# A change to a kernel

A Trainium2 kernel in raw Bass. Each change is traced through the code before it is run; then its result is given, and at the end why.

## The inputs

From the reference program:

~~~python
kernel_name = 'mk_conv_seq_d2_conv_nhwc64_f43b41'
~~~

The reference program's inputs, by name, type and shape:

~~~text
x: float32 [8, 64, 64, 64]
L0_conv_wf: float32 [64, 8]
L0_conv_bf: float32 [8]
L0_conv_wg: float32 [64, 8]
L0_conv_bg: float32 [8]
L0_conv_wh: float32 [64, 64]
L0_conv_bh: float32 [64]
L0_conv_gamma: float32 []
L1_conv_Wq: float32 [64, 64]
L1_conv_bq: float32 [64]
L1_conv_Wk: float32 [64, 64]
L1_conv_bk: float32 [64]
L1_conv_Wv: float32 [64, 64]
L1_conv_bv: float32 [64]
L1_conv_gamma: float32 [1]
~~~

## The kernel

This version passes the check below. Parts that the changes do not touch are left out, as marked.

~~~python
from contextlib import ExitStack
import concourse.bass as bass
from concourse import mybir
F32 = mybir.dt.float32
F16 = mybir.dt.float16
BF16 = mybir.dt.bfloat16
I32 = mybir.dt.int32
ALU = mybir.AluOpType
ACT = mybir.ActivationFunctionType
AX_X = mybir.AxisListType.X
ds = bass.ds
P = 128
BANK = 512
EXPONENT_BITS = 0x7F800000
HALF_TOP = 14
def attention_pair_kernel(nc, x, wf, bf, wg, bg, wh, bh, gamma0, wq, bq, wk, bk, wv, bv, gamma1, out):
    B, H, W, C = x.shape
    N = H * W
    CK = wf.shape[1]
    T = N // P
    C1 = C + 1
    CH = 2 * BANK
    NCH = N // CH
    BPC = CH // P
    KS = 4 * CK
    KM = KS + 2
    HIGH = 2 * KS
    KX = HIGH + KS + 1
    UP = 12
    MAX_UP = 15
    GFW = 2 * CK
    PW = GFW + C
    PAIRS = BPC // 2
    RT = T // BPC
    ATN = N // BANK
    ATS = T * ATN
    U0 = 8
# ... lines 38 to 51 stand in the diff
    SQ = CH // SUMS
    GROUP = 4
    ADDS = T // GROUP * (GROUP - 1) - 1
    TILES = BPC * ATN
    UNITS = 2 * NCH
# ... lines 57 to 63 left out
    with ExitStack() as ctx:
        def sb(name, shape, dt):
            return ctx.enter_context(nc.sbuf_tensor(name, shape, dt))
        def sem(name):
            return ctx.enter_context(nc.semaphore(name))
        score_banks = ctx.enter_context(nc.psum_tensor("score_banks", [P, 4, BANK], F32))
        sum_banks = ctx.enter_context(nc.psum_tensor("sum_banks", [P, 4, BANK], F32))
# ... lines 71 to 75 left out
        b0 = sb("b0", [P, PW], F32)
# ... lines 77 to 96 left out
        ident = sb("ident", [P, P], F32)
        ident_h = sb("ident_h", [P, P], F16)
        ones_h = sb("ones_h", [P, 1], F16)
        ones_w = sb("ones_w", [P, P // SUMS], F32)
        credit = sb("credit", [P, 14], F32)
        proj = sb("proj", [P, 2, T, PW], F32)
        fg_high = sb("fg_high", [P, T, 2, CK], F16)
        fg_low = sb("fg_low", [P, T, 2, CK], F16)
# ... lines 105 to 111 left out
        g_stack = sb("g_stack", [P, T, P], F16)
        f_stack = sb("f_stack", [P, T, P], F16)
        c_stack = sb("c_stack", [P, 2, BPC, KM], F16)
        g_tr = sb("g_tr", [P, 2, N], F16)
# ... lines 116 to 125 stand in the diff
        k_high = sb("k_high", [P, N], F16)
        k_low = sb("k_low", [P, N], F16)
        v1 = sb("v1", [P, T, C], F32)
# ... lines 129 to 143 left out
        w_in, x_loaded, y_stored = sem("w_in"), sem("x_loaded"), sem("y_stored")
        ident_zero, stack_zero, ident_f, ident_ready, const_ready = sem("ident_zero"), sem("stack_zero"), sem("ident_f"), sem("ident_ready"), sem("const_ready")
        w_ready = sem("w_ready")
        xt_ps, xt_dve = sem("xt_ps"), sem("xt_dve")
        pj_ps, pj_act = sem("pj_ps"), sem("pj_act")
        high_ready, low_ready, g_stacked, f_stacked = sem("high_ready"), sem("low_ready"), sem("g_stacked"), sem("f_stacked")
        pool_go = sem("pool_go")
# ... lines 151 to 156 stand in the diff
        x_abs_ready, bound_ps, w1s_ready = sem("x_abs_ready"), sem("bound_ps"), sem("w1s_ready")
        coef_ps, coef_sb = sem("coef_ps"), sem("coef_sb")
        v1_ps, v1_sb, v1_biased, h_biased = sem("v1_ps"), sem("v1_sb"), sem("v1_biased"), sem("h_biased")
        qk_ps, high_done, low_done = sem("qk_ps"), sem("high_done"), sem("low_done")
        k_copied = [sem(f"k_copied_{j}") for j in range(NCH)]
        s_ready, bias_ready, exp1_done, pv1_done = sem("s_ready"), sem("bias_ready"), sem("exp1_done"), sem("pv1_done")
        row_ready, chunk_w_ready = sem("row_ready"), sem("chunk_w_ready")
# ... lines 164 to 169 stand in the diff
        o_dve, o_ps = sem("o_dve"), sem("o_ps")
        block = ctx.enter_context(nc.Block())
        N_W = 25
# ... lines 173 to 178 left out
        pair_a, pair_b = score_banks[:, 0:2, :], score_banks[:, 2:4, :]
        pair_c, pair_d = sum_banks[:, 2:4, :], sum_banks[:, 0:2, :]
# ... lines 181 to 190 left out
        def _(sp):
            def load(image):
                sp.dma_start(x_in[:, :, :], x_t[image]).then_inc(x_loaded, 16)
# ... lines 194 to 208 left out
            sp.dma_start(b1v[:, :], bv.partition_broadcast(P)).then_inc(w_in, 16)
            sp.dma_start(hb_raw[:, :], bh.unsqueeze(1)).then_inc(w_in, 16)
            sp.dma_start(gammas[:, 0:1], gamma0.partition_broadcast(P)).then_inc(w_in, 16)
            sp.dma_start(gammas[:, 1:2], gamma1.partition_broadcast(P)).then_inc(w_in, 16)
            sp.wait_ge(xt_ps, RT)
            load(1 % B)
            sp.wait_ge(xt_ps, 2 * RT)
            load(2 % B)
            with sp.Fori(0, B) as image:
# ... lines 218 to 229 stand in the diff
            sp.wait_ge(y_stored, 16 * (NCH * B + FREE))
        @block.gpsimd
        def _(pool):
            nc.gpsimd.memset(ident[:], 0.0).then_inc(ident_zero, 1)
# ... lines 234 to 237 left out
            nc.gpsimd.tensor_copy(ident_h[:], ident[:]).then_inc(ident_ready, 1)
            nc.gpsimd.memset(g_stack[:], 0.0).then_inc(const_ready, 1)
            nc.gpsimd.memset(f_stack[:], 0.0).then_inc(stack_zero, 1)
            nc.gpsimd.memset(c_stack[:], 0.0).then_inc(const_ready, 1)
            pool.wait_ge(stack_zero, 1)
            nc.gpsimd.memset(f_stack[:, :, KS:KM], 2.0 ** MAX_UP).then_inc(const_ready, 1)
            nc.gpsimd.memset(ones_w[:], 1.0).then_inc(const_ready, 1)
            nc.gpsimd.memset(ones_h[:], 1.0).then_inc(const_ready, 1)
            nc.gpsimd.memset(credit[:, 0:1], 0.0).then_inc(exp0_done, FREE_ST)
            nc.gpsimd.memset(credit[:, 1:2], 0.0).then_inc(a_used, FREE_A)
            nc.gpsimd.memset(credit[:, 2:3], 0.0).then_inc(pv0_done, FREE_E0)
# ... lines 249 to 287 stand in the diff
                if i == 0:
                    return
                pool.wait_ge(exp0_done, step + 1 + FREE_ST)
                if i == 1:
                    pool.wait_ge(pv0_done, (image * NCH + max(q - 1, 0)) * T + FREE_E0)
                    nc.gpsimd.tensor_tensor(acc, e_whole[:, 0, :], e_whole[:, 1, :], ALU.add).then_inc(e_added, 1)
                    return
# ... lines 295 to 312 stand in the diff
                for k in range(PAIRS):
                    t = r * BPC + 2 * k
                    mm = nc.tensor.transpose(bank[:, k * P:(k + 1) * P],
                                             x_in[:, t:t + 2, :].rearrange("p a c -> p (a c)"), ident[:, :])
                mm.then_inc(xt_ps, 1)
            def project0(par, r, pair):
                for k in range(PAIRS):
                    cols = slice((r * PAIRS + k) * P, (r * PAIRS + k + 1) * P)
                    for a in range(2):
                        rows = slice(a * C, (a + 1) * C)
                        mm = nc.tensor.matmul(pair[:, a, k * P:k * P + PW], x_tr[par][rows, cols], w0[rows, :],
                                              start=True, stop=True)
                mm.then_inc(pj_ps, 1)
            def project_v(half, pair):
                for k in range(T // 4):
                    cols = slice((half * (T // 4) + k) * P, (half * (T // 4) + k + 1) * P)
                    for a in range(2):
                        rows = slice(a * C, (a + 1) * C)
                        mm = nc.tensor.matmul(pair[:, a, k * C:(k + 1) * C], mid_tr[rows, cols], w1v[rows, :],
                                              start=True, stop=True)
                mm.then_inc(v1_ps, 1)
            def project_qk(par, r, pair):
                for a in range(2):
                    rows = slice(a * C, (a + 1) * C)
                    mm = nc.tensor.matmul(pair[:, a, :], w1s[rows, par, :], mid_tr[rows, r * BANK:(r + 1) * BANK],
# ... lines 338 to 343 left out
            def turn_stack(n, bank):
                src = f_stack if n % 2 == 0 else g_stack
                out = bank.bitcast(F16)
                for k in range(BPC):
                    block_of = k if n % 2 == 0 else 2 * (k % PAIRS) + k // PAIRS
                    mm = nc.tensor.transpose(out[:, k * P:(k + 1) * P], src[:, (n // 2) * BPC + block_of, :], ident_h[:, :])
                mm.then_inc(unit_ps, 1)
            def max_pass_tiles(ahead, blk, js, banks=2):
                image, par, q = ahead
                for j in js:
                    pe.wait_ge(a_used, image * ATS + q * TILES + blk * ATN + j + 1 + FREE_A - banks)
                    nc.tensor.matmul(sum_banks[:, (2 + j % banks) % 4, :],
                                     g_tr[HIGH:KX, par, q * CH + blk * P:q * CH + (blk + 1) * P],
                                     f_tr[HIGH:KX, par, j * BANK:(j + 1) * BANK], start=True, stop=True).then_inc(a_ready, 1)
            def max_rows(image, q):
                step = image * NCH * T + q * T + MROW_AT
                pe.wait_ge(max_split, image * NCH + q + 1)
                pe.wait_ge(exp0_done, step - 1 + 1 + FREE_ST)
                half = 2 * ((MROW_AT + 1) % 2)
                for k in range(BPC):
                    mm = nc.tensor.matmul(score_banks[0:KM, half + k // 4, (k % 4) * P:(k % 4 + 1) * P],
                                          c_stack[:, (q + 1) % 2, k, :], ident_h[:, :], start=True, stop=True)
                mm.then_inc(mrow_ps, 1)
            def first_max_rows():
                pe.wait_ge(a_used, TILES + EARLY * ATN + FREE_A)
                pe.wait_ge(max_split, 1)
                for k in range(BPC):
                    mm = nc.tensor.matmul(score_banks[0:KM, k // 4, (k % 4) * P:(k % 4 + 1) * P],
                                          c_stack[:, 0, k, :], ident_h[:, :], start=True, stop=True)
                mm.then_inc(mrow_ps, 1)
            def scores0(image, par, q, i, ahead=None, blk=None, js=()):
                pe.wait_ge(exp0_done, image * NCH * T + q * T + i + 1)
                for h in range(2):
                    mm = nc.tensor.matmul(score_banks[:, 2 * (i % 2) + h, :], f_tr[0:KM, par, i * P:(i + 1) * P],
                                          g_tr[0:KM, par, q * CH + h * BANK:q * CH + (h + 1) * BANK],
                                          start=True, stop=True)
                    if h == 1:
                        mm.then_inc(st_ready, 1)
                    if js:
                        max_pass_tiles(ahead, blk, js[h:h + 1])
            def values0(image, par, q, i):
# ... lines 385 to 390 stand in the diff
                                          skip_group_check=True)
                if i == T - 1:
                    mm.then_inc(v0_full, 1)
                    return
                if on_pool(i):
                    mm.then_inc(pv0_done, 1)
                    return
                if i == GROUP - 1:
                    pe.wait_ge(mid_ready, image * NCH + q + FREE)
                sum_of(e_whole[:, i % U0, :], i == GROUP - 1, False).then_inc(pv0_done, 1)
            def last_sums0(image, q):
                sum_of(e_whole[:, (T - 1) % U0, :], False, False)
                pe.wait_ge(e_added, (image * NCH + q + 1) * ADDS)
                sum_of(e_sum[:, q % 2, :], False, True).then_inc(pv0_done, 1)
            def sum_of(terms, first, final):
                for c in range(SUMS):
                    rows = slice(c * (P // SUMS), (c + 1) * (P // SUMS))
# ... lines 408 to 420 stand in the diff
                return (image, par, q) if q < NCH else (image + 1, 1 - par, q - NCH)
# ... lines 422 to 435 stand in the diff
                    if i < LAST:
                        scores0(image, par, q, i, after(image, par, q + 1), EARLY + i // 4, tiles)
                    else:
                        scores0(image, par, q, i, after(image, par, q + 2), (i - LAST) // 4, tiles)
                    if i == MROW_AT:
                        max_rows(image, q)
                    if q == 0 or i > CATCH_AT:
                        if i >= LAG0:
                            values0(image, par, q, i - LAG0)
                    elif i < LAG0:
                        values0(image, par, q - 1, T - LAG0 + i)
                    elif i == LAG0:
# ... lines 448 to 453 stand in the diff
                            values0(image, par, q, i - LAG0)
            def scores1(image, i, k, u):
                pe.wait_ge(bias_ready, image * STEPS1 + k + 1)
                for h in range(2):
                    col = (u % NCH) * CH + h * BANK
                    bank = score_banks[:, 2 * (u % 2) + h, :]
                    for k_part in (k_high, k_low):
                        for c in range(2):
                            mm = nc.tensor.matmul(bank[c * C:(c + 1) * C, :], q_split[:, query_col(i) + c * C:query_col(i) + (c + 1) * C],
                                                  k_part[:, col:col + BANK], start=k_part is k_high, stop=k_part is k_low,
                                                  skip_group_check=True)
                mm.then_inc(s_ready, 1)
            def values1(image, t, u):
# ... lines 467 to 470 left out
                pe.wait_ge(exp1_done, image * STEPS1 + t * U1 + u + 1)
                for half in range(2):
                    mm = nc.tensor.matmul(sum_banks[half * C:(half + 1) * C, j, :],
                                          v_scaled[:, u // NCH, j, :], half_of_chunk(u, half),
# ... lines 475 to 481 stand in the diff
                                                 ident[:, :])
                    mm.then_inc(o_ps, 1)
# ... lines 484 to 529 left out
            pe.wait_ge(unit_sb, 2 * UNITS)
            first_max_rows()
            def image_steps(image, par):
                for q in range(NCH):
                    chunk0(image, par, q)
                ahead, last = image + 2, NCH - 1
                pe.wait_ge(a_used, ((image + 1) * NCH + 1) * TILES + EARLY * ATN + FREE_A)
                pe.wait_ge(w1s_ready, image + 1)
# ... lines 538 to 551 stand in the diff
                        pe.wait_ge(mid_ready, image * NCH + 4 + FREE)
                        project_qk(par, 3, pair_d)
# ... lines 554 to 556 left out
                    elif u == 2:
                        pe.wait_ge(x_loaded, 16 * (ahead + 1))
                        pe.wait_ge(low_done, 2 * (image * NCH + 4))
# ... lines 560 to 568 left out
                    elif u == 5:
                        pe.wait_ge(xt_dve, ahead * RT + 4)
                        project0(par, 1, pair_c)
                        pe.wait_ge(pj_act, ahead * RT + 1)
                        project0(par, 2, pair_d)
                    elif u == 6:
                        pe.wait_ge(pj_act, ahead * RT + 2)
# ... lines 576 to 586 stand in the diff
                            pe.wait_ge(pj_act, ahead * RT + 3)
                        if t == 1 and u == 1:
                            pe.wait_ge(pj_act, ahead * RT + 4)
                        if not first or u >= LAG1:
# ... lines 591 to 595 left out
                pe.wait_ge(f_stacked, (ahead + 1) * 4)
                pe.wait_ge(g_stacked, (ahead + 1) * 4)
                for n in range(4):
                    pe.wait_ge(bias_ready, (image + 1) * STEPS1 - (1 if n < 2 else 0) + FREE_S1)
                    turn_stack(n, score_banks[:, n, :])
                pe.wait_ge(unit_sb, ahead * UNITS + 1)
# ... lines 602 to 609 stand in the diff
            with pe.Fori(0, B // 2) as two:
                for par in range(2):
                    image_steps(two * 2 + par, par)
        @block.scalar
        def _(act):
            def max_rows(chunk, place, bank):
                act.wait_ge(mrow_ps, chunk + 1)
                nc.scalar.copy(g_cols[KS:KM, place * CH:(place + 1) * CH].rearrange("p (a n) -> p a n", a=2),
                               score_banks[KS:KM, bank:bank + 2, :]).then_inc(mrow_sb, 1)
            def copy_values0(image, q):
# ... lines 620 to 625 stand in the diff
                    if i == MROW_AT:
                        max_rows(image * NCH + q + 1, (par * NCH + q + 1) % (2 * NCH), 2 * ((i + 1) % 2))
                    act.wait_ge(st_ready, step + 1)
                    act.wait_ge(pv0_done, step + 1)
# ... lines 630 to 633 left out
                    nc.scalar.activation(e_whole[:, i % U0, :].rearrange("p (a n) -> p a n", a=2),
                                         score_banks[:, 2 * (i % 2):2 * (i % 2) + 2, :],
                                         ACT.Exp, bias=no_bias[:, 0:1], scale=down0[:, par:par + 1]
# ... lines 637 to 642 stand in the diff
                               pair_cols(pair)[:, :, :, 0:PW]).then_inc(pj_act, 1)
            def projected_v(image, half, pair):
                act.wait_ge(v1_ps, 2 * image + half + 1)
                nc.scalar.copy(v1[:, half * (T // 2):(half + 1) * (T // 2), :].rearrange("p (k a) c -> p a k c", a=2),
                               pair.rearrange("p a (k c) -> p a k c", c=C)).then_inc(v1_sb, 1)
# ... lines 648 to 653 left out
            def k_first(image, par, r, pair):
                high(image, par, r, pair, k_high, slice(C, P))
            def turned_unit(image, n, bank, par):
                act.wait_ge(unit_ps, image * UNITS + n + 1)
                dst = f_tr if n % 2 == 0 else g_tr
# ... lines 659 to 663 left out
            for image in range(2):
                for n in range(UNITS):
                    turned_unit(image, n, score_banks[:, n % 4, :], image)
            max_rows(0, 0, 0)
            def image_steps(image, par):
# ... lines 669 to 684 stand in the diff
                        act.wait_ge(bias_ready, step + 1 + FREE_S1)
                        nc.scalar.activation(e_whole[:, u, :], e_whole[:, u, :], ACT.Exp, bias=exp_bias[:, u:u + 1],
# ... lines 687 to 700 left out
                for n in range(4):
                    turned_unit(ahead, n, score_banks[:, n, :], par)
# ... lines 703 to 710 stand in the diff
                for par in range(2):
                    image_steps(two * 2 + par, par)
        @block.vector
        def _(dve):
            class Chain:
# ... lines 716 to 719 left out
                def link(self, ins):
                    self.count(ins)
                    self.wait()
                def wait(self):
                    dve.wait_ge(dve_step, self.base + self.n)
            chain = Chain()
            nc.vector.memset(bound_in[C:C1, :], 1.0).then_inc(const_ready, 1)
            def weights():
# ... lines 728 to 740 left out
                nc.vector.tensor_copy(mid_t[:, :], sum_banks[0:C, 0, 0:P]).then_inc(coef_sb, 1)
                dve.wait_ge(coef_ps, 2)
# ... lines 743 to 752 stand in the diff
                nc.vector.tensor_copy(x_tr[par][:, r * BANK:(r + 1) * BANK], bank).then_inc(xt_dve, 1)
            def scan_x(image, par):
                dve.wait_ge(xt_dve, (image + 1) * RT)
# ... lines 756 to 759 left out
                nc.vector.reduce_max(x_abs[:, :], x_abs2[:, :], AX_X).then_inc(x_abs_ready, 1)
            def scales(image, par, bank):
# ... lines 762 to 770 left out
                nc.vector.tensor_scalar(w1s[:, par, :], w1[:, :], up[:, 0:1], None, ALU.mult).then_inc(w1s_ready, 1)
            def block_max(chunk, blk, js, banks=2):
                for j in js:
                    dve.wait_ge(a_ready, chunk * TILES + blk * ATN + j + 1)
# ... lines 775 to 782 stand in the diff
                    tiles = range(2 * (i % 4), 2 * (i % 4) + 2)
                    if i < LAST:
# ... lines 785 to 803 stand in the diff
                cols = slice(q * BANK, (q + 1) * BANK)
                chain.link(nc.vector.tensor_tensor(sum_banks[:, 1, :], sum_banks[:, 1, :], v_sb[:, :], ALU.mult))
                nc.vector.tensor_tensor(mid_tr[:, cols], sum_banks[:, 1, :], x_tr[par][:, cols], ALU.add
                                        ).then_inc(mid_ready, 1)
            def rebase(value):
                chain.base, chain.n = value, 0
            def low(image, par, r, pair, dst, high_part, rows, out_rows, n):
                dve.wait_ge(high_done, 2 * (image * NCH + r) + n + 1)
                nc.vector.scalar_tensor_tensor(chunk_of(dst[out_rows, :], r), pair[rows, :, :],
# ... lines 813 to 821 stand in the diff
                dve.wait_ge(pj_act, (image + 1) * RT)
                chain.link(nc.vector.tensor_tensor(fg_of(par), fg_of(par), b0[:, 0:GFW].unsqueeze(1)
                                                   .to_broadcast([P, T, GFW]), ALU.add))
# ... lines 825 to 866 left out
            dve.wait_ge(f_stacked, 4)
            dve.wait_ge(g_stacked, 4)
            fg_scales(1)
            fg_scaled(1, 1)
            fg_high_part(1, 1)
# ... lines 872 to 878 stand in the diff
            def image_steps(image, par):
                start = image * PER_IMAGE + START
# ... lines 881 to 895 stand in the diff
                    chain.link(nc.vector.tensor_tensor_reduce(
                        out=part_scr[:, :], in0=part_sum[:, par, :], in1=chunk_w[:, par, :], scale=1.0, scalar=0.0,
                        op0=ALU.mult, op1=ALU.add, accum_out=row_sum1[:, par:par + 1]))
                    chain.link(nc.vector.reciprocal(inv_sum1[:, par:par + 1], row_sum1[:, par:par + 1]))
                    chain.count(nc.vector.tensor_scalar(norm_w[:, par, :], chunk_w[:, par, :], inv_sum1[:, par:par + 1],
                                                       None, ALU.mult))
                def weigh_values(i, par):
                    chain.wait()
# ... lines 904 to 909 left out
                def steps1(t, first, n=0):
                    for u in range(U1):
# ... lines 912 to 914 left out
                        dve.wait_ge(pv1_done, k + 1)
                        nc.vector.tensor_scalar(e_whole[:, u, :], score_banks[:, 2 * (u % 2):2 * (u % 2) + 2, :]
                                                .rearrange("p a n -> p (a n)"), neg_down[:, par:par + 1], None, ALU.mult, ALU.min,
                                                accum_out=exp_bias[:, u:u + 1]).then_inc(bias_ready, 1)
                        if j == NCH - 1:
                            dve.wait_ge(bias_ready, k + 1 + FREE_S1)
# ... lines 921 to 928 stand in the diff
                        if n == 1 and u == 0:
                            fg_bias(image + 2, par)
# ... lines 931 to 948 left out
                with dve.Fori(5, T // 2) as t:
                    rebase(start + L0 + LINK_PIECES + t * (2 * LINK_BLOCK) - LINK_W)
                    steps1(t, False)
                    assert chain.n == 2 * LINK_BLOCK
                rebase(start + PER_IMAGE - LINK_W - LINK_BOUND)
                scan_x(image + 2, par)
# ... lines 955 to 968 stand in the diff
                for par in range(2):
                    image_steps(two * 2 + par, par)
# ... lines 971 to 988 left out
~~~

## The check

Each version is built for the chip and then run in the instruction-level simulator with its race detector on. The run must end, and the outputs must be finite and agree with the reference within bounds. A version can fail by a data race, a semaphore race, a deadlock, NaN or inf, wrong values, a read of memory that it has not written, or a refusal by the build. The simulator fills memory that was never written with NaN and refuses most reads of bytes that still belong to an earlier tile. The race detector takes semaphore waits and drains, with what follows from them, as order. Queue order serves between TensorE's matmuls and transposes, except in the row-tile case below; on another engine it does not order a compute instruction's write after an earlier compute instruction's read, whatever the distance. It also counts as data races, when nothing orders them, two engines on one PSUM bank and 32-partition quadrant, reads included; two matmuls from different row tiles of one tiling mode into one bank and quadrant; and two Pool instructions in which different Q7 cores both read or both write the same 16 partitions, the cores being counted from each operand's start partition. A wait on an engine's compute instruction covers its earlier compute instructions. Most reads of SBUF or PSUM bytes last written under another tensor's name are refused, padding included.

## Change 1, to the kernel above

~~~diff
--- before.py
+++ after.py
@@ -38,14 +38,17 @@
     U1 = 2 * NCH
     LAG0 = 4
     LAG1 = 7
+    STACK_AT, H_PARTS = 7, 8
+    BACK = (2, 3, 0, 1)
     STEPS0, STEPS1 = NCH * T, T * NCH
     FREE_ST, FREE_A, FREE_E0, FREE_S1, FREE_E1 = 2, 4, U0, 2, U1
-    FREE = 1
+    FREE, FREE_Y = 1, 3
     EARLY = U0 // 4
     LAST = T - U0
     MROW_AT = LAST + 2
-    SPREAD_AT = 5
-    FINISH_AT = 6
+    PICK_AT = 5
+    SPREAD_AT = 6
+    FINISH_AT = 7
     CATCH_AT = 8
     DELAY = 1
     SUMS = 4
@@ -116,10 +119,11 @@
         f_tr = sb("f_tr", [P, 2, N], F16)
         tile_max = sb("tile_max", [P, BPC, ATN], F32)
         row_max0 = sb("row_max0", [P, BPC], F32)
-        max_rest = sb("max_rest", [P, BPC], F32)
+        c_whole = sb("c_whole", [P, BPC], F32)
         v_sb = sb("v_sb", [P, BANK], F32)
         e_sum = sb("e_sum", [P, 2, CH], F32)
-        inv_d = sb("inv_d", [P, SQ], F32)
+        d_sb = sb("d_sb", [P, SQ], F32)
+        inv_sum0 = sb("inv_sum0", [P, BPC], F32)
         e_whole = sb("e_whole", [P, U1, CH], F32)
         o_tr = sb("o_tr", [P, NCH, BANK], F32)
         q_split = sb("q_split", [P, N], F16)
@@ -151,6 +155,7 @@
         fg_abs_ready, fg_top_ready = sem("fg_abs_ready"), sem("fg_top_ready")
         unit_ps, unit_sb = sem("unit_ps"), sem("unit_sb")
         a_ready, a_used = sem("a_ready"), sem("a_used")
+        row_max_ready, c_high_ready = sem("row_max_ready"), sem("c_high_ready")
         max_split, mrow_ps, mrow_sb = sem("max_split"), sem("mrow_ps"), sem("mrow_sb")
         st_ready, exp0_done, pv0_done = sem("st_ready"), sem("exp0_done"), sem("pv0_done")
         mid_ready = sem("mid_ready")
@@ -164,6 +169,7 @@
         y_act, y_dve = sem("y_act"), sem("y_dve")
         dve_step = sem("dve_step")
         h_weighted, v0_full, v0_copied = sem("h_weighted"), sem("v0_full"), sem("v0_copied")
+        d_copied, sums_picked = sem("d_copied"), sem("sums_picked")
         inv_ready, inv_spread = sem("inv_ready"), sem("inv_spread")
         e_added = sem("e_added")
         v_scaled_ready = sem("v_scaled_ready")
@@ -218,12 +224,13 @@
                 for j in range(NCH):
                     cols = slice(j * CH, (j + 1) * CH)
                     for part, done in ((k_high, high_done), (k_low, low_done)):
-                        sp.wait_ge(done, 2 * (image * NCH + j + 1))
+                        sp.wait_ge(done, 2 * (image * NCH + j) + 1)
                         sp.dma_start(part[0:C, cols], part[C:P, cols]).then_inc(k_copied[j], 16)
+                following = (image + 3) % B
                 sp.wait_ge(xt_ps, (image + 3) * RT)
-                load((image + 3) % B)
+                load(following)
                 for j in range(NCH):
-                    sp.wait_ge(y_act if j % 2 == 0 else y_dve, image * (NCH // 2) + j // 2 + 1 + FREE)
+                    sp.wait_ge(y_act if j < 2 else y_dve, image * (NCH // 2) + j % 2 + 1 + (FREE_Y if j < 2 else FREE))
                     sp.dma_start(out_t[image, :, j * BPC:(j + 1) * BPC, :],
                                  y_out[:, j * BPC:(j + 1) * BPC, :]).then_inc(y_stored, 16)
             sp.wait_ge(x_loaded, (3 + B) * 16)
@@ -249,39 +256,75 @@
             nc.gpsimd.memset(credit[:, 3:4], 0.0).then_inc(bias_ready, FREE_S1)
             nc.gpsimd.memset(credit[:, 4:5], 0.0).then_inc(pv1_done, FREE_E1)
             nc.gpsimd.memset(no_bias[:], 0.0).then_inc(const_ready, 1)
-            for n, (free, by) in enumerate(((y_act, FREE), (y_dve, FREE), (mid_ready, FREE), (y_stored, 16 * FREE),
+            for n, (free, by) in enumerate(((y_act, FREE_Y), (y_dve, FREE), (mid_ready, FREE), (y_stored, 16 * FREE),
                                                (v0_copied, FREE))):
                 nc.gpsimd.memset(credit[:, 8 + n:9 + n], 0.0).then_inc(free, by)
             pool.wait_ge(const_ready, N_CONST)
             pool.wait_ge(h_weighted, 2)
-            def stack(image, after_units=True):
+            def split_max(chunk, place):
+                pool.wait_ge(row_max_ready, chunk + 1)
+                c_high, c_low = c_stack[:, place % 2, :, KS], c_stack[:, place % 2, :, KS + 1]
+                pool.sem_inc(pool_go, 1)
+                nc.gpsimd.tensor_scalar(c_high, row_max0[:, :], -2.0 ** -MAX_UP, None, ALU.mult).then_inc(c_high_ready, 1)
+                nc.gpsimd.tensor_scalar(c_whole[:, :], row_max0[:, :], -2.0 ** -MAX_UP, None, ALU.mult
+                                        ).then_inc(c_high_ready, 1)
+                pool.wait_ge(c_high_ready, 2 * (chunk + 1))
+                nc.gpsimd.tensor_tensor(c_low, c_whole[:, :], c_high, ALU.subtract).then_inc(max_split, 1)
+            def top_of_all(image):
                 pool.wait_ge(fg_abs_ready, image + 1)
                 pool.sem_inc(pool_go, 1)
                 nc.gpsimd.partition_all_reduce(fg_top[:, :], fg_abs[:, :], P,
                                                bass.bass_isa.ReduceOp.max).then_inc(fg_top_ready, 1)
-                one = ones_h[:, :].unsqueeze(2).unsqueeze(3).to_broadcast([P, T, 2, CK])
-                for half, (part, ready) in enumerate(((fg_high, high_ready), (fg_low, low_ready))):
+            one = ones_h[:, :].unsqueeze(2).unsqueeze(3).to_broadcast([P, T, 2, CK])
+            def stack_f(half, second):
+                src = (fg_high, fg_low)[half][:, :, 1, :].unsqueeze(2).to_broadcast([P, T, 2, CK])
+                col = 2 * CK * half + HIGH * second
+                dst = f_stack[:, :, col:col + 2 * CK].rearrange("p t (r c) -> p t r c", r=2)
+                nc.gpsimd.tensor_tensor(dst, src, one, ALU.mult).then_inc(f_stacked, 1)
+            def stack_g(half, second):
+                src = (fg_high, fg_low)[half][:, :, 0, :].unsqueeze(2).to_broadcast([P, T, 2, CK])
+                col = HIGH * second
+                dst = g_stack[:, :, col:col + KS].rearrange("p t (r a c) -> p t r a c", r=2, a=2)[:, :, :, half, :]
+                nc.gpsimd.tensor_tensor(dst, src, one, ALU.mult).then_inc(g_stacked, 1)
+            def stack(image):
+                top_of_all(image)
+                for half, ready in enumerate((high_ready, low_ready)):
                     pool.wait_ge(ready, image + 1)
-                    if after_units and half == 0:
+                    if image > 0 and half == 0:
                         pool.wait_ge(unit_ps, image * UNITS)
-                    src = part[:, :, 1, :].unsqueeze(2).to_broadcast([P, T, 2, CK])
-                    for col in (2 * CK * half, HIGH + 2 * CK * half):
-                        dst = f_stack[:, :, col:col + 2 * CK].rearrange("p t (r c) -> p t r c", r=2)
-                        nc.gpsimd.tensor_tensor(dst, src, one, ALU.mult).then_inc(f_stacked, 1)
-                    src = part[:, :, 0, :].unsqueeze(2).to_broadcast([P, T, 2, CK])
-                    for col in (0, HIGH):
-                        dst = g_stack[:, :, col:col + KS].rearrange("p t (r a c) -> p t r a c", r=2, a=2)[:, :, :, half, :]
-                        nc.gpsimd.tensor_tensor(dst, src, one, ALU.mult).then_inc(g_stacked, 1)
-            def bias_h(image, par):
-                pool.wait_ge(pj_act, (image + 1) * RT)
-                h = proj[:, par, :, GFW:PW]
-                nc.gpsimd.tensor_tensor(h, h, b0[:, GFW:PW].unsqueeze(1).to_broadcast([P, T, C]), ALU.add
-                                        ).then_inc(h_biased, 1)
+                    for second in range(2):
+                        stack_f(half, second)
+                    for second in range(2):
+                        stack_g(half, second)
+            def bias_h(par, first, n):
+                h = proj[:, par, first:first + n, GFW:PW]
+                nc.gpsimd.tensor_tensor(h, h, b0[:, GFW:PW].unsqueeze(1).to_broadcast([P, n, C]), ALU.add
+                                        ).then_inc(h_biased, n * H_PARTS // T)
             def bias_v(image, half):
                 pool.wait_ge(v1_sb, 2 * image + half + 1)
                 v = v1[:, half * (T // 2):(half + 1) * (T // 2), :]
                 nc.gpsimd.tensor_tensor(v, v, b1v[:, :].unsqueeze(1).to_broadcast([P, T // 2, C]), ALU.add
                                         ).then_inc(v1_biased, 1)
+            def second_layer(image, par):
+                ahead = image + 2
+                bias_v(image, 0)
+                bias_v(image, 1)
+                top_of_all(ahead)
+                for part in range(8):
+                    if part == 0:
+                        pool.wait_ge(high_ready, ahead + 1)
+                        pool.wait_ge(unit_ps, ahead * UNITS)
+                    if part == 4:
+                        pool.wait_ge(low_ready, ahead + 1)
+                    pool.wait_ge(bias_ready, image * STEPS1 + (STACK_AT + part) * NCH + 3 + FREE_S1)
+                    if part % 4 < 2:
+                        stack_f(part // 4, part % 2)
+                    else:
+                        stack_g(part // 4, part % 2)
+                pool.wait_ge(pj_act, (ahead + 1) * RT)
+                for part in range(H_PARTS):
+                    pool.wait_ge(bias_ready, image * STEPS1 + (STACK_AT + 8 + part) * NCH + 3 + FREE_S1)
+                    bias_h(par, part * (T // H_PARTS), T // H_PARTS)
             def add_probs(image, q, i):
                 step = image * NCH * T + q * T + i
                 acc = e_sum[:, q % 2, :]
@@ -295,18 +338,19 @@
                 pool.wait_ge(e_added, (image * NCH + q) * ADDS + adds_with(i) - 1)
                 nc.gpsimd.tensor_tensor(acc, acc, e_whole[:, i % U0, :], ALU.add).then_inc(e_added, 1)
             for par in range(2):
-                stack(par, par == 1)
-                bias_h(par, par)
+                stack(par)
+                pool.wait_ge(pj_act, (par + 1) * RT)
+                bias_h(par, 0, T)
+            split_max(0, 0)
             with pool.Fori(0, B // 2) as two:
                 for par in range(2):
                     for q in range(NCH):
                         for i in range(T):
+                            if i == LAST:
+                                split_max((two * 2 + par) * NCH + q + 1, par * NCH + q + 1)
                             if on_pool(i):
                                 add_probs(two * 2 + par, q, i)
-                    bias_v(two * 2 + par, 0)
-                    bias_v(two * 2 + par, 1)
-                    stack(two * 2 + par + 2)
-                    bias_h(two * 2 + par + 2, par)
+                    second_layer(two * 2 + par, par)
         @block.tensor
         def _(pe):
             def turn_x(r, bank):
@@ -385,6 +429,8 @@
                 pe.wait_ge(exp0_done, image * NCH * T + q * T + i + 1 + FREE_ST)
                 if i == 0:
                     pe.wait_ge(v0_copied, image * NCH + q + FREE)
+                    if q == 0:
+                        pe.wait_ge(y_act, image * (NCH // 2) + FREE_Y)
                 for half in range(2):
                     mm = nc.tensor.matmul(sum_banks[half * C:(half + 1) * C, 0, :], proj[:, par, i, GFW:PW],
                                           e_whole[:, i % U0, half * BANK:(half + 1) * BANK], start=i == 0, stop=i == T - 1,
@@ -408,13 +454,20 @@
                     mm = nc.tensor.matmul(sum_banks[rows, 1, 0:SQ], ones_w[:, :], terms[:, c * SQ:(c + 1) * SQ],
                                           start=first, stop=final, skip_group_check=True)
                 return mm
+            def pick0(image, q):
+                pe.wait_ge(d_copied, image * NCH + q + 1)
+                one_of_each = ident[:, :].rearrange("p (c r) -> p c r", c=SUMS)[:, :, 0]
+                for k in range(SQ // P):
+                    mm = nc.tensor.matmul(sum_banks[:, 1, SQ + k * SUMS:SQ + (k + 1) * SUMS], d_sb[:, k * P:(k + 1) * P],
+                                          one_of_each, start=True, stop=True, skip_group_check=True)
+                mm.then_inc(sums_picked, 1)
             def spread0(image, q):
                 pe.wait_ge(inv_ready, image * NCH + q + 1)
-                for part in range(2):
+                for k in range(BPC // 2):
                     for half in range(2):
-                        row = (half * 2 + part) * (P // SUMS)
-                        mm = nc.tensor.matmul(sum_banks[half * C:(half + 1) * C, 1, part * SQ:(part + 1) * SQ],
-                                              ident[:, row:row + 1].to_broadcast([P, C]), inv_d[:, :],
+                        b = half * (BPC // 2) + k
+                        mm = nc.tensor.matmul(sum_banks[half * C:(half + 1) * C, 1, k * P:(k + 1) * P],
+                                              inv_sum0[:, b:b + 1].to_broadcast([P, C]), ident[:, :],
                                               start=True, stop=True, skip_group_check=True)
                 mm.then_inc(inv_spread, 1)
             def after(image, par, q):
@@ -422,14 +475,13 @@
             def chunk0(image, par, q):
                 if q == 0:
                     pe.wait_ge(bias_ready, image * STEPS1 + FREE_S1)
-                    pe.wait_ge(h_biased, image + 1)
+                    pe.wait_ge(h_biased, (image + 1) * H_PARTS)
                     pe.wait_ge(unit_sb, (image + 2) * UNITS)
                 pe.wait_ge(mrow_sb, image * NCH + q + 1)
                 for i in range(T):
                     step = image * NCH * T + q * T + i
                     tiles = range(2 * (i % 4), 2 * (i % 4) + 2)
                     if q == 0 and i == 0:
-                        pe.wait_ge(y_act, image * (NCH // 2) + FREE)
                         pe.wait_ge(y_dve, image * (NCH // 2) + FREE)
                     if i == MROW_AT + 1:
                         pe.wait_ge(mrow_sb, image * NCH + q + 2)
@@ -448,6 +500,8 @@
                         last_sums0(image, q - 1)
                     else:
                         values0(image, par, q, i - LAG0 - DELAY)
+                        if i == PICK_AT:
+                            pick0(image, q - 1)
                         if i == SPREAD_AT:
                             spread0(image, q - 1)
                         if i == CATCH_AT:
@@ -475,7 +529,7 @@
                                           start=i == 0, stop=True, skip_group_check=True)
                 mm.then_inc(pv1_done, 1)
             def turn_back(image):
-                for j in range(NCH):
+                for j in BACK:
                     pe.wait_ge(o_dve, image * NCH + j + 1)
                     for k in range(BANK // P):
                         mm = nc.tensor.transpose(sum_banks[:, j, k * P:(k + 1) * P], o_tr[:, j, k * P:(k + 1) * P],
@@ -538,14 +592,19 @@
                 pe.wait_ge(mid_ready, image * NCH + 3 + FREE)
                 project_qk(par, 0, pair_c)
                 values0(image, par, last, T - 4)
+                def first_scores():
+                    pe.wait_ge(low_done, 2 * (image * NCH + 2))
+                    pe.wait_ge(k_copied[0], 32 * (image + 1))
+                    scores1(image, 0, 0, 0)
                 pe.wait_ge(exp0_done, (image + 1) * NCH * T - 1 + FREE_ST)
                 project_qk(par, 1, pair_a)
                 for i in range(T - 3, T):
                     values0(image, par, last, i)
                 last_sums0(image, last)
                 project_qk(par, 2, pair_b)
+                pick0(image, last)
+                first_scores()
                 spread0(image, last)
-                pe.wait_ge(low_done, 2 * (image * NCH + 1))
                 project_v(0, pair_c)
                 def between_scores(u):
                     if u == 0:
@@ -576,11 +635,12 @@
                         project0(par, 3, pair_c)
                 def steps1(t, first):
                     for u in range(U1):
-                        if first and u < 2:
-                            pe.wait_ge(low_done, 2 * (image * NCH + 2 + u))
-                        if first and u < NCH:
+                        if first and u == 1:
+                            pe.wait_ge(low_done, 2 * (image * NCH + 3))
+                        if first and 0 < u < NCH:
                             pe.wait_ge(k_copied[u], 32 * (image + 1))
-                        scores1(image, t * 2 + u // NCH, t * U1 + u, u)
+                        if not first or u > 0:
+                            scores1(image, t * 2 + u // NCH, t * U1 + u, u)
                         if first:
                             between_scores(u)
                         if first and u == LAG1:
@@ -602,8 +662,12 @@
                 bound_of_qk(ahead, score_banks[:, 0, :])
                 for u in range(NCH, U1):
                     values1(image, T // 2 - 1, u)
-                pe.wait_ge(w1s_ready, ahead + 1)
-                for n in range(4, UNITS):
+                    if u == NCH + 1:
+                        pe.wait_ge(w1s_ready, ahead + 1)
+                        for n in range(4, 6):
+                            pe.wait_ge(unit_sb, ahead * UNITS + n - 3)
+                            turn_stack(n, score_banks[:, n - 4, :])
+                for n in range(6, UNITS):
                     pe.wait_ge(unit_sb, ahead * UNITS + n - 3)
                     turn_stack(n, score_banks[:, n - 4, :])
                 turn_back(image)
@@ -620,6 +684,9 @@
                 act.wait_ge(v0_full, image * NCH + q + 1)
                 act.wait_ge(mid_ready, image * NCH + q + FREE)
                 nc.scalar.copy(v_sb[:, :], sum_banks[:, 0, :]).then_inc(v0_copied, 1)
+            def copy_sums0(image, q):
+                act.wait_ge(pv0_done, (image * NCH + q + 1) * T + FREE_E0)
+                nc.scalar.copy(d_sb[:, :], sum_banks[:, 1, 0:SQ]).then_inc(d_copied, 1)
             def chunk0(image, par, q):
                 for i in range(T):
                     step = image * NCH * T + q * T + i
@@ -637,6 +704,8 @@
                                          ).then_inc(exp0_done, 1)
                     if q > 0 and i == LAG0 - 1:
                         copy_values0(image, q - 1)
+                    if q > 0 and i == LAG0:
+                        copy_sums0(image, q - 1)
             def projected0(image, par, r, pair):
                 act.wait_ge(pj_ps, image * RT + r + 1)
                 nc.scalar.copy(proj[:, par, r * BPC:(r + 1) * BPC, :].rearrange("p (k a) n -> p a k n", a=2),
@@ -669,16 +738,17 @@
                 for q in range(NCH):
                     chunk0(image, par, q)
                 ahead = image + 2
+                k_first(image, par, 0, pair_c)
                 q_high(image, par, 0, pair_c)
-                k_first(image, par, 0, pair_c)
+                k_first(image, par, 1, pair_a)
                 q_high(image, par, 1, pair_a)
-                k_first(image, par, 1, pair_a)
                 copy_values0(image, NCH - 1)
+                copy_sums0(image, NCH - 1)
+                k_first(image, par, 2, pair_b)
                 q_high(image, par, 2, pair_b)
-                k_first(image, par, 2, pair_b)
                 projected_v(image, 0, pair_c)
+                k_first(image, par, 3, pair_d)
                 q_high(image, par, 3, pair_d)
-                k_first(image, par, 3, pair_d)
                 def steps1(t, first):
                     for u in range(U1):
                         step = image * STEPS1 + t * U1 + u
@@ -703,8 +773,8 @@
                 for n in range(4, UNITS):
                     turned_unit(ahead, n, score_banks[:, n - 4, :], par)
                 act.wait_ge(y_stored, (image * NCH + FREE) * 16)
-                for j in range(0, NCH, 2):
-                    act.wait_ge(o_ps, image * NCH + j + 1)
+                for j in BACK[2:]:
+                    act.wait_ge(o_ps, image * NCH + BACK.index(j) + 1)
                     nc.scalar.copy(y_out[:, j * BPC:(j + 1) * BPC, :].rearrange("p k c -> p (k c)"), sum_banks[:, j, :]
                                    ).then_inc(y_act, 1)
             with act.Fori(0, B // 2) as two:
@@ -743,10 +813,10 @@
                 chain.count(nc.vector.reduce_max(x_coef[:, :], sum_banks[:, 1, 0:P], AX_X))
                 chain.link(nc.vector.reduce_max(b_coef_raw[:, :], sum_banks[:, 0, 0:P], AX_X))
                 nc.vector.tensor_scalar(b_coef[:, :], b_coef_raw[:, :], 2.0 ** -100, None, ALU.max).then_inc(coef_sb, 1)
-            LINK_PIECES, LINK_MAX, LINK_ATT = 7, 2, 1
+            LINK_PIECES, LINK_ATT = 7, 1
             LINK_BOUND, LINK_W = SCANS + 4, 3
             LINK_BLOCK = LINK_W
-            L0 = NCH * (LINK_MAX + LINK_ATT)
+            L0 = NCH * LINK_ATT
             PER_IMAGE = L0 + LINK_PIECES + T * LINK_BLOCK + LINK_BOUND
             def turned_x(image, par, r, bank):
                 dve.wait_ge(xt_ps, image * RT + r + 1)
@@ -775,8 +845,10 @@
                     nc.vector.reduce_max(tile_max[:, blk, j:j + 1], sum_banks[:, (2 + j % banks) % 4, :], AX_X
                                          ).then_inc(a_used, 1)
             def invert_sums0(image, q):
-                dve.wait_ge(pv0_done, (image * NCH + q + 1) * T + FREE_E0)
-                nc.vector.reciprocal(inv_d[:, :], sum_banks[:, 1, 0:SQ]).then_inc(inv_ready, 1)
+                dve.wait_ge(sums_picked, image * NCH + q + 1)
+                nc.vector.reciprocal(inv_sum0[:, :].rearrange("p (c k) -> p k c", c=SUMS),
+                                     sum_banks[:, 1, SQ:SQ + BPC].rearrange("p (k c) -> p k c", c=SUMS)
+                                     ).then_inc(inv_ready, 1)
             def chunk0(image, par, q):
                 ahead = image * NCH + q + 1
                 for i in range(T):
@@ -785,19 +857,18 @@
                         block_max(ahead, EARLY + i // 4, tiles)
                     else:
                         block_max(ahead + 1, (i - LAST) // 4, tiles)
-                    if q > 0 and i == LAG0:
+                    if q > 0 and i == PICK_AT:
                         invert_sums0(image, q - 1)
                     if q > 0 and i == FINISH_AT:
                         finish0(image, par, q - 1)
                     if i == LAST - 1:
-                        split_max(ahead, (par * NCH + q + 1) % (2 * NCH))
-            def split_max(chunk, place):
+                        row_max(ahead)
+            def row_max(chunk, first=False):
                 dve.wait_ge(a_used, (chunk + 1) * TILES + FREE_A)
-                c_high, c_low = c_stack[:, place % 2, :, KS], c_stack[:, place % 2, :, KS + 1]
-                chain.link(nc.vector.reduce_max(row_max0[:, :], tile_max[:, :, :], AX_X))
-                chain.link(nc.vector.tensor_scalar(c_high, row_max0[:, :], -2.0 ** -MAX_UP, None, ALU.mult))
-                nc.vector.scalar_tensor_tensor(c_low, row_max0[:, :], -2.0 ** -MAX_UP, c_high,
-                                               ALU.mult, ALU.subtract).then_inc(max_split, 1)
+                if not first:
+                    dve.wait_ge(max_split, chunk)
+                nc.vector.reduce_max(row_max0[:, :], tile_max[:, :, :], AX_X).then_inc(row_max_ready, 1)
+                dve.wait_ge(row_max_ready, chunk + 1)
             def finish0(image, par, q):
                 dve.wait_ge(inv_spread, image * NCH + q + 1)
                 dve.wait_ge(v0_copied, image * NCH + q + 1 + FREE)
@@ -813,9 +884,9 @@
                                                b1s[rows, par:par + 1], chunk_of(high_part[rows, :], r),
                                                ALU.add, ALU.subtract).then_inc(low_done, 1)
             def q_low(image, par, r, pair):
-                low(image, par, r, pair, q_split, q_split, slice(0, C), slice(C, P), 0)
+                low(image, par, r, pair, q_split, q_split, slice(0, C), slice(C, P), 1)
             def k_rest(image, par, r, pair):
-                low(image, par, r, pair, k_low, k_high, slice(C, P), slice(C, P), 1)
+                low(image, par, r, pair, k_low, k_high, slice(C, P), slice(C, P), 0)
             def fg_of(par):
                 return proj[:, par, :, 0:GFW]
             def fg_bias(image, par):
@@ -872,7 +943,7 @@
             fg_rest(1, 1)
             with dve.Fori(PIECES_AT, BPC) as blk:
                 block_max(0, blk, range(ATN), 4)
-            split_max(0, 0)
+            row_max(0, True)
             with dve.Fori(0, EARLY) as blk:
                 block_max(1, blk, range(ATN), 4)
             START = chain.n
@@ -881,15 +952,15 @@
                 rebase(start)
                 for q in range(NCH):
                     chunk0(image, par, q)
+                k_rest(image, par, 0, pair_c)
                 q_low(image, par, 0, pair_c)
-                k_rest(image, par, 0, pair_c)
+                k_rest(image, par, 1, pair_a)
                 q_low(image, par, 1, pair_a)
-                k_rest(image, par, 1, pair_a)
                 invert_sums0(image, NCH - 1)
-                q_low(image, par, 2, pair_b)
+                k_rest(image, par, 2, pair_b)
                 finish0(image, par, NCH - 1)
                 assert chain.n == L0
-                k_rest(image, par, 2, pair_b)
+                q_low(image, par, 2, pair_b)
                 def weigh_chunks(i, par):
                     dve.wait_ge(chunk_w_ready, image * T + i + 1)
                     dve.wait_ge(exp1_done, image * STEPS1 + (i + 1) * NCH)
@@ -921,8 +992,8 @@
                             nc.vector.tensor_reduce(neg_row1[:, odd:odd + 1], exp_bias[:, odd * NCH:(odd + 1) * NCH],
                                                     AX_X, ALU.min).then_inc(row_ready, 1)
                         if first and u == 0:
+                            k_rest(image, par, 3, pair_d)
                             q_low(image, par, 3, pair_d)
-                            k_rest(image, par, 3, pair_d)
                         if first and u in (2, 3):
                             for r in (2 * u - 4, 2 * u - 3):
                                 turned_x(image + 2, par, r, (pair_d if u == 2 else pair_c)[:, r % 2, :])
@@ -955,14 +1026,14 @@
                 weigh_chunks(T - 1, 1)
                 weigh_values(T - 1, 1)
                 scales(image + 2, par, score_banks[:, 0, :])
-                dve.wait_ge(pv1_done, (image + 1) * STEPS1 + FREE_E1)
                 for j in range(NCH):
+                    dve.wait_ge(pv1_done, (image + 1) * STEPS1 - (NCH - 1 - j) + FREE_E1)
                     nc.vector.scalar_tensor_tensor(out=o_tr[:, j, :], in0=sum_banks[:, j, :], scalar=gammas[:, 1:2],
                                                    in1=mid_tr[:, j * BANK:(j + 1) * BANK], op0=ALU.mult, op1=ALU.add
                                                    ).then_inc(o_dve, 1)
                 dve.wait_ge(y_stored, (image * NCH + FREE) * 16)
-                for j in range(1, NCH, 2):
-                    dve.wait_ge(o_ps, image * NCH + j + 1)
+                for j in BACK[:2]:
+                    dve.wait_ge(o_ps, image * NCH + BACK.index(j) + 1)
                     nc.vector.tensor_copy(y_out[:, j * BPC:(j + 1) * BPC, :].rearrange("p k c -> p (k c)"),
                                           sum_banks[:, j, :]).then_inc(y_dve, 1)
             with dve.Fori(0, B // 2) as two:
~~~

### Trace

1. The diff, hunk by hunk.
- Constants: `BACK`, `FREE_Y = 3`, `STACK_AT`, `H_PARTS`, `PICK_AT/SPREAD_AT/FINISH_AT = 5/6/7`.
- Buffers: `max_rest` becomes `c_whole`, `inv_d` becomes `d_sb`, `inv_sum0` is new.
- Semaphores: `row_max_ready`, `c_high_ready`, `d_copied`, `sums_picked`.
- SP: `k_copied` DMAs wait for the odd count; output stores wait `y_act` for j<2 and `y_dve` for the rest.
- Pool: gains `split_max`; stacking and `bias_h` are cut into parts paced by `bias_ready`.
- PE: `pick0`, new `spread0`, `first_scores`, the moved `y_act` wait, the `BACK` order, earlier `turn_stack` 4 and 5.
- ACT: `copy_sums0`, k before q, y banks 0 and 1.
- DVE: the reciprocal of picked sums, `row_max` in place of `split_max`, k before q, per-bank `pv1_done` waits, y banks 2 and 3.

2. Sizes: B·H·W gives N = 4096 when NCH = 4 and T = 32 (`project_qk` uses r = 0..3). CH = 1024, BPC = 8, ATN = 8, TILES = 64, LAST = 24, MROW_AT = 26, EARLY = 2, SQ = 256. `d_sb` is as large as `inv_d` was; `inv_sum0` adds 32 bytes per partition. Space is no issue.

3. Are the k/q counts still right after the swap? ACT now issues k_first(r) then q_high(r), so k of chunk j is `high_done` number 2(4·image+j)+1. SP waits for exactly that. DVE's `k_rest` uses n = 0 and waits for the same number; `q_low` uses n = 1. While DVE reads rows 64–127 for `k_rest`, ACT reads rows 0–63 of the pair: different quadrants. The counts agree.

4. Can `first_scores` block the queue or hit a busy bank? It waits `low_done >= 2*(image*NCH+2)`, so pair_a (score banks 0,1) and pair_c are read out, and `k_copied[0] >= 32*(image+1)`, both copies of chunk 0. DVE reaches q_low(1) before `invert_sums0`, which needs `pick0`, already ahead of `first_scores` on PE. No cycle. The removed `low_done` wait before `project_v` is implied by this stronger one.

5. Sum path. `last_sums0` completes `pv0_done`; ACT copies bank 1 columns 0–255 to `d_sb`; `pick0` waits `d_copied`, then writes columns 256–263 of the same bank. DVE waits `sums_picked`; PE's `spread0` waits `inv_ready`. Each engine's turn on bank 1 is separated. Block index: `d_sb` row 32c, column 128k+p holds block 2c+k, and `"p (c k) -> p k c"` stores it at 2c+k; `spread0` reads b = 4·half+k. Right. Is `inv_sum0` overwritten too early? The next reciprocal waits on the next `pick0`, which PE issues after this `spread0`, and TensorE matmuls complete in program order by the Trainium skill's TensorE page.

6. Output. `o_dve` for j = 2 is 3, then 4, 1, 2. PE writes bank 2 when DVE can only be on bank 3. DVE copies banks 2 and 3 (o_ps 1, 2), ACT copies 0 and 1 (o_ps 3, 4). SP for j = 0,1 waits y_act 2·image+4, +5; `values0` at q = 0, i = 0 of the next image waits 2·image+5. Bank 1's first write follows on PE. Max tiles use banks 2 and 3, guarded by `y_dve`. Closed.

7. The chain: `finish0` links once per chunk, so chain.n = 4 = L0 = NCH*LINK_ATT, which the assert checks. `h_biased`: 32·8/32 = 8 in the prologue, 8 ones per later image, matching `(image + 1) * H_PARTS`.

8. `row_max` / Pool `split_max`, the write side. DVE waits `a_used >= (chunk+1)*64+4`, waits `max_split >= chunk` before overwriting `row_max0`, then waits its own `row_max_ready`, which guards `tile_max` against the next `block_max`. On Pool `c_high_ready >= 2*(chunk+1)` orders the two products before the subtract. These are sound.

9. The read side: who orders PE's read of `c_stack` after Pool's write? PE's `max_rows(image, q)` is untouched: `pe.wait_ge(max_split, image * NCH + q + 1)`, then it reads `c_stack[:, (q + 1) % 2, k, :]`. Pool's write for it is `split_max((two * 2 + par) * NCH + q + 1, par * NCH + q + 1)`. Run image 0, q = 0. `split_max(0, 0)` raises max_split to 1. `split_max(1, 1)`, at Pool's i = 24, writes half 1 and raises it to 2. PE at i = 26 waits for 1, already met in `first_max_rows`, and reads half 1. The wait is one short. For a middle case, image 1, q = 2: the wait is 7, while the chunk-7 split makes it 8. The same shortfall appears at q = 3.

10. How did the former version hold with that value? `split_max` ran on DVE at i = 23, ahead of the next chunk's `block_max`. PE's `scores0` at i = 26 runs tiles 4 and 5; `max_pass_tiles` with j = 5 waits for base+5+1+4−2 = base+8, of which 4 are credit, so four DVE reductions issued after the split. A wait on an engine's compute instruction covers its earlier compute instructions, so the split was covered through `a_used`. With the split on Pool that wait reaches `row_max` only.

11. Does another route carry Pool's split to PE by i = 26? DVE's `row_max(1)` waits max_split ≥ 1, the previous split. `e_added` in `last_sums0` at q covers chunk q−1, before the split at i = 24. PE's other wait in `max_rows` is `exp0_done` through step 25. ACT's waits ahead of its exponentials are partly left out, but reusing slot 25 % 8 concerns step 17, whose Pool add precedes the split. No printed path orders the three Pool writes before the PE read.

12. Pool's paced stack and `bias_h` parts wait `bias_ready` at steps up to (7+8+7)·4+3, below 128, so they end; some DVE pieces lines are left out.

13. Weighing: the `c_stack` accesses, Pool's writes of columns KS and KS+1 and TensorE's read in `max_rows`, are unordered from the first image's first chunk. In time Pool may well finish first and give correct values, but a detector working from semaphores should report it regardless. Nothing found earlier stops the run. The forecast is a data race on `c_stack`.

Verdict before the run: it fails with a data race (chance of passing: 4 in 100).

### Result

The version failed with a data race.

~~~text
RaceCondition: Single-core race (core 0)
READ(c_stack) without proper synchronization with prior op WRITE(c_stack) which is Pool instruction #70, but this READ is only synchronized with Pool instructions through #65.
Prior Instruction I-377 :  PL TensorScalarPtr out=[dt.float16@c_stack_set+304:[[544, 128], [34, 8]]] in=[dt.float32@row_max0_set:[[8, 128], [1, 8]], -0.000030517578125] op0=AluOpType.mult reverse0=False op1=AluOpType.bypass reverse1=False apply_transpose=False is_tensor_scalar_addr=False is_scalar_tensor_tensor=False is_tensor_tensor_scan=False negate_second_output=False  update:S[c_high_ready]++1
Current Instruction I-2749 :  PE Matmult wait:S[exp0_done]>=R[PE_tmp_2746] out=[dt.float32@score_banks_set+1024:[[2048, 34], [1, 128]]] in=[dt.float16@ident_h_set:[[128, 128], [1, 128]], dt.float16@c_stack_set+272:[[544, 128], [1, 34]]] start_tensor_calc=True stop_tensor_calc=True tile_size=(128, 64) tile_position=(0, 0) 
~~~

## Trying a fix

Step 9 already found this fault. Pool #70 (`I-377`) is the `c_high` product of `split_max(1, 1)`: offset 304 is half 1 (272) plus column `KS` (32). The PE read at offset 272 is `max_rows`, k = 0. Only its `max_split` wait is short; `first_max_rows` needs just chunk 0.

~~~diff
--- before.py
+++ after.py
@@ -402,5 +402,5 @@
             def max_rows(image, q):
                 step = image * NCH * T + q * T + MROW_AT
-                pe.wait_ge(max_split, image * NCH + q + 1)
+                pe.wait_ge(max_split, image * NCH + q + 2)
                 pe.wait_ge(exp0_done, step - 1 + 1 + FREE_ST)
                 half = 2 * ((MROW_AT + 1) % 2)
~~~

The split of chunk `image * NCH + q + 1` raises `max_split` to `image * NCH + q + 2`, and its subtract covers both products. No cycle shows: that split needs DVE's `row_max` at i = 23 and Pool work no later than i = 23, all fed by PE steps before 26. The next split's increment follows the counted one on Pool. The remaining risk is a second fault in the reordered second layer or left-out lines, which the first message hid. Chance of passing: 84 in 100.

The patched version passed the check.

The pass confirms that one wait value was the fault and that it adds no deadlock under the check; the patched version was not run on a chip. The patch cures the race. It adds no more order than the read needs: PE no longer may enter `max_rows` ahead of Pool's split, and the split stays on Pool as the change set out. The printed code shows no second wait to mend, since `first_max_rows` reads half 0 and waits for one split.

## Why change 1 failed

The Trainium skill's architecture overview gives the rule: engines run in parallel, and only semaphores order them. Before the change the wait was equally short, but the split was DVE work issued ahead of later `block_max` reductions, which PE's `a_used` wait at i = 26 covered. A chip is exposed too: PE could transpose old row maxima into the score bias. How often that would happen was not run.

The trace in hindsight. The forecast was right. Step 9 decided it by counting, and both of its cases recount correctly. Step 10 rightly names the old protection: j = 5 waits for base+8, less 4 of credit, so four reductions issued after the split. One slip stands in step 2: the code has `N = H * W`, not B·H·W; the sizes that follow from N = 4096 are right.

Step 11 rested partly on ACT waits that are left out, and step 12 on unprinted DVE lines. The message settles step 11: nothing carries PE past Pool #65. The pass of the patched version settles for the check that steps 3 to 8 and 12 hide no second fault.

To carry over. When a producer moves to another engine, recount every consumer's wait value against the increment it needs: a wait that is one short may have been covered by another semaphore of the old engine.
